# A change to a kernel

A Trainium2 kernel in raw Bass. Each change is traced through the code before it is run; then its result is given, and at the end why.

## The inputs

The reference program's inputs, by name, type and shape:

~~~text
x: float32 [16, 256, 128]
ctx_1024: float32 [16, 64, 128]
L0_attn_gamma: float32 [128]
L0_attn_w_q: float32 [128, 1024]
L0_attn_w_kv: float32 [128, 2048]
L0_attn_null_kv: float32 [16, 4, 64]
L0_attn_q_scale: float32 [64]
L0_attn_k_scale: float32 [64]
L0_attn_w_out: float32 [1024, 128]
L0_xattn_wq: float32 [16, 8, 8]
L0_xattn_bq: float32 [16, 8]
L0_xattn_wk: float32 [16, 8, 8]
L0_xattn_bk: float32 [16, 8]
L0_xattn_wv: float32 [16, 8, 8]
L0_xattn_bv: float32 [16, 8]
L0_xattn_wo: float32 [128, 128]
L0_xattn_bo: float32 [128]
L0_ffn_W1: float32 [8, 512, 128]
L0_ffn_b1: float32 [8, 512]
L0_ffn_W2: float32 [8, 128, 512]
L0_ffn_b2: float32 [8, 128]
~~~

## The kernel

This version passes the check below. Parts that the changes do not touch are left out, as marked.

~~~python
import math
from contextlib import ExitStack
import numpy as np
import concourse.bass as bass
from concourse import mybir
F32 = mybir.dt.float32
F32R = mybir.dt.float32r
ALU = mybir.AluOpType
ACT = mybir.ActivationFunctionType
AX = mybir.AxisListType
P = 128
NB, SEQ = 16, 256
NT = SEQ // P
H, DH = 16, 64
HP = H // 2
HD = H * DH
NULLS = 2
NN = H * NULLS
CTX = 64
XH, XD = 16, 8
XHALF = 8
GROUPS = 8
INTER = 512
OC = INTER // P
EPS = 1e-5
ATTN_SCALE = 8.0
SEED_SCALE = 65536.0
MASKED = 1e30
QK_CHUNKS = 8
V_CHUNKS = 8
QK_DVE, QK_ACT = (), (0, 1, 2, 3, 4, 5, 6, 7)
V_DVE, V_ACT = (2,), (0, 1, 3, 4, 5, 6, 7)
PT_DVE, PT_ACT = (0, 2, 6, 8, 10), (1, 3, 4, 5, 7, 9, 11)
PC = 12
TILE_PC = (4, 8)
XC = 4
def slopes():
    start = 2.0 ** (-2.0 ** (-(math.log2(H) - 3.0)))
    return np.array([start * start ** i for i in range(H)], dtype=np.float32)
class Steps:
    def __init__(self, sem):
        self.sem, self.n = sem, 0
    def mark(self, ins):
        ins.then_inc(self.sem, 1)
        self.n += 1
    def value(self):
        return self.n
    def wait(self, eng):
        eng.wait_ge(self.sem, self.value())
def chunks_to(chunks, n, c):
    return len(chunks) * n + sum(k <= c for k in chunks)
def score_heads(t, c):
    n = 4 if t == 0 else 2
    return [2 * (n * (c // 2) + j) + c % 2 for j in range(n)]
def score_bank(t, c):
    return ((0 if t == 0 else TILE_PC[0]) + c) % 3
def need(eng, sem, value):
    if not (isinstance(value, int) and value <= 0):
        eng.wait_ge(sem, value)
def program(nc, x, ctxT, gamma, w_q, w_kv, wqT, wvT, wout, nk, nvT, q_scale, k_scale,
            xwq, xwk, xwv, xbq, xbk, xbv, xwoT, xbo, w1b, w2T, b2, ident_in, dist_in, nullbias_in,
            hmask_in, hmask2_in, out):
    with ExitStack() as ctx:
        def sb(name, shape, dt=F32):
            return ctx.enter_context(nc.sbuf_tensor(name, shape, dt))
        def sem(name):
            return ctx.enter_context(nc.semaphore(name))
        psS = [ctx.enter_context(nc.psum_tensor(f"psS{k}", [P, 512], F32)) for k in range(3)]
        psT = [ctx.enter_context(nc.psum_tensor(f"psT{k}", [P, 512], F32)) for k in range(2)]
        psJ = [ctx.enter_context(nc.psum_tensor(f"psJ{k}", [P, 512], F32)) for k in range(2)]
        psY_bank = ctx.enter_context(nc.psum_tensor("psY", [P, 512], F32))
        psY = [psY_bank[:, P * t:P * (t + 1)] for t in range(NT)]
        ident = sb("ident", [P, P])
        alibi = sb("alibi", [P, H, SEQ])
        nullbias = sb("nullbias", [P, NT, NN])
        xwide = sb("xwide", [P, XH // 4, 2, 32])
        hmask2 = sb("hmask2", [P, XHALF])
        gam = sb("gam", [P, 1])
        qks2 = sb("qks2", [P, 2])
        kscale = sb("kscale", [P, 1])
        wqk_hi = sb("wqk_hi", [P, 2 * HD], F32R)
        wqk_lo = sb("wqk_lo", [P, 2 * HD], F32R)
        wn_hi = sb("wn_hi", [P, NN], F32R)
        wn_lo = sb("wn_lo", [P, NN], F32R)
        m_hi = sb("m_hi", [P, H * P], F32R)
        m_lo = sb("m_lo", [P, H * P], F32R)
        null_v = sb("null_v", [NN, P])
        nkst = sb("nkst", [NN, 8])
# ... lines 89 to 98 left out
        w12raw = sb("w12raw", [P, 2, P])
        w12 = sb("w12", [P, 2, P])
        xin = sb("xin", [P, NT, P])
        xn = sb("xn", [P, NT, P])
        xnT_hi = [sb(f"xnT_hi{k}", [P, SEQ], F32R) for k in range(2)]
        xnT_lo = [sb(f"xnT_lo{k}", [P, SEQ], F32R) for k in range(2)]
        qk = [[sb(f"qk{k}_{t}", [P, 2 * HD]) for t in range(NT)] for k in range(2)]
        sq = sb("sq", [P, 2 * HD])
# ... lines 107 to 114 left out
        nullmin = sb("nullmin", [P, NT, H])
        qT = sb("qT", [P, HP, SEQ])
        kT = sb("kT", [P, HP, SEQ])
        val = sb("val", [P, NT, H * P])
        xres = sb("xres", [P, NT, P])
# ... lines 120 to 130 left out
        x1b = sb("x1b", [P, NT, P])
        x1T = sb("x1T", [P, SEQ])
        xqT = sb("xqT", [P, SEQ])
        kexp = sb("kexp", [P, XHALF, CTX])
        vexp = [sb(f"vexp{k}", [P, XH // 4, 2, 32]) for k in range(2)]
# ... lines 136 to 143 left out
        x2b = r1
        x2T = x1T
        r3 = r2
        x3 = sb("x3", [P, NT, P])
        LN = ("ln1", "ln2", "ln3", "ln4")
# ... lines 149 to 188 left out
        pv_done = sem("pv_done")
# ... lines 190 to 228 left out
        h2_added = sem("h2_added")
# ... lines 230 to 262 left out
        x2b_ready = sem("x2b_ready")
# ... lines 264 to 267 left out
        def schedule(iteration):
            for i in range(NB):
                iteration(i, i % 2 == 1, (i - 1) // 2)
        def stages(i):
            return i + 3 < NB, i + 2 < NB, i + 1 < NB, i >= 1, i >= 2, 1 <= i < NB - 1
# ... lines 273 to 305 left out
            def ffn_load(g):
                sp.dma_start(w1s[:], w1_dram[:, g]).then_inc(ffn_loaded, 16)
                sp.dma_start(w2s[:], w2_dram[:, g]).then_inc(ffn_loaded, 16)
                sp.dma_start(b2s[:], b2[g]).then_inc(ffn_loaded, 16)
# ... lines 310 to 336 left out
        def _(pe):
            read = {}
            def take(bank, read_by, value):
                if bank in read:
                    need(pe, *read[bank])
                read[bank] = (read_by, value)
            def split_product(dst, hi, lo, whi, wlo):
                pe.matmul(dst, hi, whi, start=True, stop=False)
                pe.matmul(dst, hi, wlo, start=False, stop=False)
                return pe.matmul(dst, lo, whi, start=False, stop=True)
            def turn_null_keys():
                pe.wait_ge(nkrow_ready, 1)
                take('T0', nkT_copied, 1)
                pe.transpose(psT[0][:, 0:NN], nkrow, ident[0:NN, 0:NN]).then_inc(nkT_ready, 1)
            def merged_nulls():
                pe.wait_ge(h_loaded, 16 * 2)
                take('T0', wn_split, 1)
                take('T1', wn_split, 1)
                for h in list(range(0, H, 2)) + list(range(1, H, 2)):
                    r = slice(DH * (h % 2), DH * (h % 2) + DH)
                    mm = pe.matmul(psT[h % 2][:, NULLS * (h // 2):NULLS * (h // 2 + 1)], wqT_s[r, h // 2, :],
                                   nkT[r, NULLS * h:NULLS * (h + 1)], start=True, stop=True)
                mm.then_inc(wn_ready, 1)
            def merged_values(c):
                if c == 0:
                    pe.wait_ge(vo_loaded, 16 * 2)
                take(f'S{c % 2}', m_split, c + 1)
                for j, h in enumerate(score_heads(0, c)):
                    r = slice(DH * (h % 2), DH * (h % 2) + DH)
                    mm = pe.matmul(psS[c % 2][:, P * j:P * (j + 1)], wvT_s[r, h // 2, :],
                                   wout_s[r, h // 2, :], start=True, stop=True)
                mm.then_inc(m_ready, 1)
            def null_values():
                take('T0', nullv_copied, 1)
                for p in range(HP):
                    mm = pe.matmul(psT[0][0:NN, 0:P], nvT_s[:, p, :], wout_s[:, p, :],
                                   start=(p == 0), stop=(p == HP - 1))
                mm.then_inc(nullv_ready, 1)
# ... lines 375 to 388 left out
            def xn_turn(n):
                pe.wait_ge(xn_ready, n + 1)
                take('J0', xnT_split, n + 1)
                for t in range(NT):
                    mm = pe.transpose(psJ[0][:, P * t:P * (t + 1)], xn[:, t, :], ident[:])
                mm.then_inc(xnT_ready, 1)
            def project_qk(n, c):
                if c == 0:
                    pe.wait_ge(xnT_split, n + 1)
                if isinstance(n, int) and n == 0 and c < 4:
                    pe.wait_ge(wsplit_ready, c + 1)
                t, j = c // 4, c % 4
                if c in QK_ACT:
                    take(f'J{c % 2}', qk_copied_act, chunks_to(QK_ACT, n, c))
                else:
                    take(f'J{c % 2}', qk_copied_dve, chunks_to(QK_DVE, n, c))
                tok, col = slice(P * t, P * (t + 1)), slice(512 * j, 512 * (j + 1))
                split_product(psJ[c % 2][:], xnT_hi[n % 2][:, tok], xnT_lo[n % 2][:, tok],
                              wqk_hi[:, col], wqk_lo[:, col]).then_inc(qk_ready, 1)
            def project_nulls(n):
                if isinstance(n, int) and n == 0:
                    pe.wait_ge(wn_split, 1)
                take('J0', nullraw_copied, n + 1)
                for t in range(NT):
                    tok = slice(P * t, P * (t + 1))
                    mm = split_product(psJ[0][:, NN * t:NN * (t + 1)], xnT_hi[n % 2][:, tok], xnT_lo[n % 2][:, tok],
                                       wn_hi[:], wn_lo[:])
                mm.then_inc(nullraw_ready, 1)
            def project_v(n, c):
                t, j = c // 4, c % 4
                if isinstance(n, int) and n == 0 and c < 4:
                    pe.wait_ge(m_split, 2 * (c // 2) + 2)
                if c in V_ACT:
                    take(f'J{c % 2}', v_copied_act, chunks_to(V_ACT, n, c))
                else:
                    take(f'J{c % 2}', v_copied_dve, chunks_to(V_DVE, n, c))
                tok, col = slice(P * t, P * (t + 1)), slice(512 * j, 512 * (j + 1))
                split_product(psJ[c % 2][:], xnT_hi[n % 2][:, tok], xnT_lo[n % 2][:, tok],
                              m_hi[:, col], m_lo[:, col]).then_inc(v_ready, 1)
            def turn_qk(n, c):
                t, half, isk = c // 4, (c // 2) % 2, c % 2
                if half == 0:
                    pe.wait_ge(qk_normed, 2 * NT * n + 2 * t + isk + 1)
                take(f'S{isk}', kT_copied if isk else qT_copied, 2 * NT * n + c // 2 + 1)
                for j in range(4):
                    col = HD * isk + P * (4 * half + j)
                    mm = pe.transpose(psS[isk][:, P * j:P * (j + 1)], qk[n % 2][t][:, col:col + P], ident[:])
                mm.then_inc(qkT_ready, 1)
            def scores(b, t, pair):
                heads, keys = (4, P) if t == 0 else (2, SEQ)
                half = pair if t == 0 else pair // 2
                pe.wait_ge(qT_copied, 2 * NT * b + 2 * t + half + 1)
                pe.wait_ge(kT_copied, 2 * NT * b + 2 * t + half + 1)
                two = (2 * pair, 2 * pair + 1)
                for c in two:
                    before = 4 * c if t == 0 else H + 2 * c
                    take(f'S{score_bank(t, c)}', scores_masked, NT * H * b + before + heads)
                for j in range(heads):
                    for c in two:
                        h = score_heads(t, c)[j]
                        r = slice(DH * (h % 2), DH * (h % 2) + DH)
                        mm = pe.matmul(psS[score_bank(t, c)][:, keys * j:keys * (j + 1)],
                                       qT[r, h // 2, P * t:P * (t + 1)], kT[r, h // 2, 0:keys], start=True, stop=True)
                        if j == heads - 1:
                            mm.then_inc(scores_ready, 1)
            def evacuated(b, c):
                if c in PT_DVE:
                    pe.wait_ge(pT_copied_dve, chunks_to(PT_DVE, b, c))
                else:
                    pe.wait_ge(pT_copied_act, chunks_to(PT_ACT, b, c))
            def turn_probs(b, c):
                t, first = (0, 0) if c < TILE_PC[0] else (1, TILE_PC[0])
                pe.wait_ge(probs_normed, PC * b + c + 1)
                if c in PT_DVE:
                    take(f'T{c % 2}', pT_copied_dve, chunks_to(PT_DVE, b, c))
                else:
                    take(f'T{c % 2}', pT_copied_act, chunks_to(PT_ACT, b, c))
                for j in range(4):
                    blk = 4 * (c - first) + j
                    h, kt = blk // (t + 1), blk % (t + 1)
                    mm = pe.transpose(psT[c % 2][:, P * j:P * (j + 1)], pr[t][:, h, P * kt:P * (kt + 1)], ident[:])
                mm.then_inc(probsT_ready, 1)
            def weigh_values(b, c):
                t, first = (0, 0) if c < TILE_PC[0] else (1, TILE_PC[0])
                last = c if c < TILE_PC[0] else V_CHUNKS - 1
                pe.wait_ge(v_copied_dve, chunks_to(V_DVE, b, last))
                pe.wait_ge(v_copied_act, chunks_to(V_ACT, b, last))
                if c == TILE_PC[0]:
                    pe.wait_ge(y_added, NT * b + 1)
                evacuated(b, c)
                for j in range(4):
                    blk = 4 * (c - first) + j
                    h, kt = blk // (t + 1), blk % (t + 1)
                    mm = pe.matmul(psY[t], pT[c % 4][:, P * j:P * (j + 1)], val[:, kt, P * h:P * (h + 1)],
                                   start=(blk == 0), stop=False)
                mm.then_inc(pv_done, 1)
            def turn_nulls(b, t):
                pe.wait_ge(pnn_ready, NT * b + t + 1)
                take('J1', pnT_copied, NT * b + t + 1)
                pe.transpose(psJ[1][0:NN, 0:P], pnn[:, t, :], ident[:]).then_inc(nullT_ready, 1)
            def weigh_nulls(b, t):
                pe.wait_ge(pnT_copied, NT * b + t + 1)
                pe.matmul(psY[t], pnT[:, t, :], null_v[:], start=False, stop=True).then_inc(y_ready, 1)
            def x1_turn(b):
                pe.wait_ge(x1_ready, b + 1)
                take('T0', x1T_copied, b + 1)
                for t in range(NT):
                    mm = pe.transpose(psT[0][:, P * t:P * (t + 1)], x1[:, t, :], ident[:])
                mm.then_inc(x1T_ready, 1)
            def cross_q(b):
                pe.wait_ge(x1T_copied, b + 1)
                take('T1', xqT_copied, b + 1)
                pe.matmul(psT[1][:, 0:SEQ], xw[:, 0, :], x1T[:], start=True, stop=True).then_inc(xqT_ready, 1)
            def cross_scores(b, t):
                if t == 0:
                    pe.wait_ge(xqT_copied, b + 1)
                    pe.wait_ge(kexp_ready, b + 1)
                for half in range(2):
                    take(f'S{half}', xs_sub, XC * b + 2 * t + half + 1)
                tok = slice(P * t, P * (t + 1))
                for half in range(2):
                    r = slice(DH * half, DH * (half + 1))
                    pe.matmul(psS[half][:], xqT[r, tok], kexp[r, :, :].rearrange("p h k -> p (h k)"),
                              start=True, stop=True).then_inc(xscores_ready, 1)
            def merge_ffn(g):
                pe.wait_ge(ffn_loaded, 48 * (g + 1))
                take('J0', w12raw_copied, 2 * g + 2)
                for c in range(OC):
                    mm = pe.matmul(psJ[0][:, 0:P + 1], w2s[:, c, :], w1s[:, c, :], start=(c == 0), stop=(c == OC - 1))
                mm.then_inc(w12raw_ready, 1)
            def turn_ffn(g):
                pe.wait_ge(w12raw_copied, 2 * g + 2)
                take('J1', w12_copied, g + 1)
                for k in range(2):
                    mm = pe.transpose(psJ[1][:, P * k:P * (k + 1)], w12raw[:, k, :], ident[:])
                mm.then_inc(w12_ready, 1)
            def turn_cross_probs(b, k):
                t, half = k // 2, k % 2
                pe.wait_ge(xprobs_normed, NT * b + t + 1)
                take(f'T{half}', xpT_copied, XC * b + k + 1)
                for j in range(4):
                    p = 4 * half + j
                    mm = pe.transpose(psT[half][:, P * j:P * (j + 1)],
                                      xp[t][:, 2 * p:2 * p + 2, :].rearrange("p h k -> p (h k)"), ident[:])
                mm.then_inc(xprobsT_ready, 1)
            def weigh_cross_values(b, t):
                if t == 0:
                    pe.wait_ge(vexp_ready, b + 1)
                    take('S2', y2_added, b + 1)
                pe.wait_ge(xpT_copied, XC * b + 2 * t + 2)
                for r in range(2):
                    for j in range(XH // 4):
                        mm = pe.matmul(psS[2][32 * j:32 * (j + 1), SEQ + P * t:SEQ + P * (t + 1)], vexp[b % 2][:, j, r, :],
                                       xpT[j // 2][:, P * (2 * (j % 2) + r):P * (2 * (j % 2) + r + 1)],
                                       start=(r == 0), stop=(r == 1))
                mm.then_inc(xpv_done, 1)
            def merge_cross_heads(b):
                pe.wait_ge(xoT_copied, b + 1)
                for t in range(NT):
                    mm = pe.matmul(psS[2][:, P * t:P * (t + 1)], xoT[:, P * t:P * (t + 1)], xwo[:],
                                   start=True, stop=True)
                mm.then_inc(y2_ready, 1)
            def x2_turn(b):
                pe.wait_ge(x2_ready, b + 1)
                take('T0', x2T_copied, b + 1)
                for t in range(NT):
                    mm = pe.transpose(psT[0][:, P * t:P * (t + 1)], x2[:, t, :], ident[:])
                mm.then_inc(x2T_ready, 1)
            def feed_forward(b, g):
                pe.wait_ge(x2T_copied, b + 1)
                pe.wait_ge(w12_copied, g + 1)
                take('T1', h2_added, b + 1)
                for t in range(NT):
                    mm = pe.matmul(psT[1][:, P * t:P * (t + 1)], x2T[:, P * t:P * (t + 1)], w12[:, 0, :],
                                   start=True, stop=True)
                mm.then_inc(h2_ready, 1)
            pe.wait_ge(c_loaded, 16 * 2)
            xn_turn(0)
            for c in range(4):
                project_qk(0, c)
            for c in range(4, QK_CHUNKS):
                project_qk(0, c)
            turn_null_keys()
            merged_values(0)
            merged_values(1)
            merged_nulls()
            merged_values(2)
            merged_values(3)
            null_values()
# ... lines 578 to 580 left out
            def iteration(i, w, g):
                d, f, a, c, e, p = stages(i)
                if i == 0:
                    xn_turn(1)
                scores(i, 0, 0)
                if c:
                    x1_turn(i - 1)
                project_v(i, 0)
                scores(i, 0, 1)
                if c:
                    cross_q(i - 1)
                if i == 0:
                    project_qk(1, 0)
                    project_qk(1, 1)
                project_v(i, 1)
                scores(i, 1, 0)
                if e:
                    x2_turn(i - 2)
                project_v(i, 2)
                if e:
                    feed_forward(i - 2, (i - 2) // 2)
                scores(i, 1, 1)
                project_v(i, 3)
                turn_probs(i, 0)
                turn_probs(i, 1)
                project_v(i, 4)
                scores(i, 1, 2)
                turn_nulls(i, 0)
                weigh_values(i, 0)
                turn_probs(i, 2)
                project_v(i, 5)
                weigh_values(i, 1)
                scores(i, 1, 3)
                turn_probs(i, 3)
                weigh_values(i, 2)
                weigh_values(i, 3)
                weigh_nulls(i, 0)
                if c:
                    cross_scores(i - 1, 0)
                project_v(i, 6)
                project_v(i, 7)
                if i == 0:
                    for k in range(2, QK_CHUNKS):
                        project_qk(1, k)
                    project_nulls(1)
                    context_kv()
                if f:
                    xn_turn(i + 2)
                if c:
                    cross_scores(i - 1, 1)
                turn_probs(i, 4)
                turn_probs(i, 5)
                if f:
                    project_qk(i + 2, 0)
                for k in range(4, PC):
                    weigh_values(i, k)
                    if k + 2 < PC:
                        turn_probs(i, k + 2)
                    if w and k == 5:
                        merge_ffn(g)
                    if a and k in (5, 7):
                        turn_qk(i + 1, k - 5)
                        turn_qk(i + 1, k - 4)
                    if f and k == 6:
                        project_qk(i + 2, 1)
                    if w and k == 7:
                        turn_ffn(g)
                    if f and k == 8:
                        project_qk(i + 2, 2)
                    if k == 9:
                        turn_nulls(i, 1)
                        if f:
                            project_qk(i + 2, 3)
                    if f and k == 10:
                        project_qk(i + 2, 4)
                weigh_nulls(i, 1)
                if c:
                    turn_cross_probs(i - 1, 0)
                    turn_cross_probs(i - 1, 1)
                if f:
                    project_qk(i + 2, 5)
                if a:
                    turn_qk(i + 1, 4)
                    turn_qk(i + 1, 5)
                if c:
                    weigh_cross_values(i - 1, 0)
                    turn_cross_probs(i - 1, 2)
                    turn_cross_probs(i - 1, 3)
# ... lines 669 to 671 left out
                if f:
                    project_qk(i + 2, 6)
                if c:
                    weigh_cross_values(i - 1, 1)
                if f:
                    project_qk(i + 2, 7)
                if c:
                    merge_cross_heads(i - 1)
# ... lines 680 to 699 left out
        def _(dve):
            steps = Steps(dve_step)
            def wait_apart(semaphore, value):
                if not isinstance(value, int):
                    value = dve.to_reg(value)
                dve.wait_ge(xin_loaded, 16)
                dve.wait_ge(semaphore, value)
            def ln_begin(name, src, tiles, count):
                for t in tiles:
                    steps.mark(dve.bn_stats(st[name][:, t, :], src[:, t, :]))
                wait_apart(dve_step, steps.value())
                for t in tiles:
                    steps.mark(dve.bn_aggr(mv[name][:, t, :], st[name][:, t, :]))
                steps.wait(dve)
                a, z = tiles[0], tiles[-1] + 1
                dve.tensor_scalar(ve[name][:, a:z], mv[name][:, a:z, 1], EPS, None, ALU.add).then_inc(var_ready[name], 1)
            def newton(y0, v, tmp, res, half):
                steps.mark(dve.tensor_tensor(tmp, y0, y0, ALU.mult))
                steps.wait(dve)
                steps.mark(dve.scalar_tensor_tensor(out=tmp, in0=tmp, scalar=-half, in1=v, op0=ALU.mult, op1=ALU.mult))
                steps.wait(dve)
                return dve.scalar_tensor_tensor(out=res, in0=tmp, scalar=1.5, in1=y0, op0=ALU.add, op1=ALU.mult)
# ... lines 722 to 732 left out
            def scale_rows():
                dve.wait_ge(s_loaded, 16 * 4)
                dve.scalar_tensor_tensor(out=kscale[:], in0=qks2[:, 0:1], scalar=-ATTN_SCALE * SEED_SCALE,
                                         in1=qks2[:, 1:2], op0=ALU.mult, op1=ALU.mult).then_inc(kscale_ready, 1)
            def split_wqk(c):
                dve.wait_ge(wq_loaded if c < 2 else wk_loaded, 16)
                col = slice(512 * c, 512 * (c + 1))
                steps.mark(dve.tensor_copy(wqk_hi[:, col], wqk_raw[:, col]))
                steps.wait(dve)
                dve.tensor_tensor(wqk_lo[:, col], wqk_raw[:, col], wqk_hi[:, col].bitcast(F32),
                                  ALU.subtract).then_inc(wsplit_ready, 1)
# ... lines 744 to 753 left out
            def norm_null_keys():
                dve.wait_ge(nkseed_ready, 1)
                steps.mark(newton(nkst[:, 3:4], nkst[:, 1:2], nkst[:, 4:5], nkst[:, 5:6], 0.5 * SEED_SCALE))
                steps.wait(dve)
                steps.mark(dve.scalar_tensor_tensor(out=nkrow[:, 0:DH], in0=nkrow[:, 0:DH], scalar=nkst[:, 5:6],
                                                    in1=nksc[:, 0:DH], op0=ALU.mult, op1=ALU.mult))
                steps.wait(dve)
                dve.tensor_copy(nkrow[:, DH:2 * DH], nkrow[:, 0:DH]).then_inc(nkrow_ready, 1)
# ... lines 762 to 773 left out
            def split_m(c):
                dve.wait_ge(m_ready, c + 1)
                hi, lo = (m[:].rearrange("p (c r d) -> p c r d", r=2, d=P)[:, 4 * (c // 2):4 * (c // 2) + 4, c % 2, :]
                          for m in (m_hi, m_lo))
                ps = psS[c % 2][:].rearrange("p (c d) -> p c d", d=P)
                steps.mark(dve.tensor_copy(hi, ps))
                steps.wait(dve)
                dve.tensor_tensor(lo, ps, hi.bitcast(F32), ALU.subtract).then_inc(m_split, 1)
            def copy_null_v():
                dve.wait_ge(nullv_ready, 1)
                dve.tensor_copy(null_v[:], psT[0][0:NN, 0:P]).then_inc(nullv_copied, 1)
            def ln1_begin(n):
                dve.wait_ge(xin_loaded, 16 * (n + 1))
                ln_begin("ln1", xin, (0, 1), n + 1)
            def ln1_end(n):
                ln_end("ln1", xin, xn, (0, 1), n + 1).then_inc(xn_ready, 1)
            def split_xnT(n):
                dve.wait_ge(xnT_ready, n + 1)
                steps.mark(dve.tensor_scalar(xnT_hi[n % 2][:], psJ[0][:, 0:SEQ], gam[:], None, ALU.mult))
                steps.wait(dve)
                dve.scalar_tensor_tensor(out=xnT_lo[n % 2][:], in0=psJ[0][:, 0:SEQ], scalar=gam[:],
                                         in1=xnT_hi[n % 2][:].bitcast(F32), op0=ALU.mult,
                                         op1=ALU.subtract).then_inc(xnT_split, 1)
            def sum_squares(n, t, half):
                dve.wait_ge(qk_squared, 2 * (NT * n + t) + half + 1)
                steps.mark(dve.tensor_reduce(ssq[:, t, H * half:H * (half + 1)],
                                             sq[:, HD * half:HD * (half + 1)].rearrange("p (h d) -> p h d", d=DH),
                                             AX.X, ALU.add))
            def floor_squares(t):
                steps.wait(dve)
                dve.tensor_scalar(ssq[:, t, :], ssq[:, t, :], 1e-24, None, ALU.max).then_inc(ssq_ready, 1)
            def norms(n, t):
                dve.wait_ge(qkseed_ready, NT * n + t + 1)
                need(dve, qk_normed, 2 * NT * (n - 1) + 2 * (t + 1) if n else 0)
                newton(seedq[:, t, :], ssq[:, t, :], newt[:, t, :], rn[:, t, :], 0.5 * SEED_SCALE).then_inc(rn_ready, 1)
# ... lines 809 to 820 left out
            def copy_qk(n, c):
                t, j = c // 4, c % 4
                dve.wait_ge(qk_ready, QK_CHUNKS * n + c + 1)
                dve.tensor_copy(qk[n % 2][t][:, 512 * j:512 * (j + 1)], psJ[c % 2][:]).then_inc(qk_copied_dve, 1)
            def copy_v(n, c):
                dve.wait_ge(v_ready, V_CHUNKS * n + c + 1)
                dve.tensor_copy(val[:, c // 4, 512 * (c % 4):512 * (c % 4) + 512], psJ[c % 2][:]).then_inc(v_copied_dve, 1)
            def copy_qT(n, k):
                t, half = k // 2, k % 2
                dve.wait_ge(qkT_ready, 4 * NT * n + 2 * k + 1)
                dve.tensor_copy(qT[:, 4 * half:4 * half + 4, P * t:P * (t + 1)],
                                psS[0][:].rearrange("p (c k) -> p c k", c=4)).then_inc(qT_copied, 1)
            def mask_scores(b, t, chunks):
                keys = P if t == 0 else SEQ
                for c in chunks:
                    wait_apart(scores_ready, PC * b + (0 if t == 0 else TILE_PC[0]) + c + 1)
                    for j, h in enumerate(score_heads(t, c)):
                        dve.tensor_tensor_reduce(pr[t][:, h, :], psS[score_bank(t, c)][:, keys * j:keys * (j + 1)],
                                                 alibi[:, h, SEQ - keys:SEQ], 1.0, nullmin[:, t, h:h + 1],
                                                 ALU.add, ALU.min, nmin[:, t, h:h + 1]).then_inc(scores_masked, 1)
            def null_shift(b, t):
                dve.wait_ge(scores_masked, NT * H * b + H * (t + 1))
                dve.tensor_tensor(nulld[:, t, :].rearrange("p (h n) -> p h n", n=NULLS),
                                  nmin[:, t, :].unsqueeze(2).broadcast_to([P, H, NULLS]),
                                  nullneg[:, t, :].rearrange("p (h n) -> p h n", n=NULLS),
                                  ALU.subtract).then_inc(nulld_ready, 1)
            def denominators(b, t):
                dve.wait_ge(pn_ready, NT * b + t + 1)
                steps.mark(dve.tensor_reduce(den[:, t, :], dparts[:, t], AX.X, ALU.add))
                steps.wait(dve)
                dve.reciprocal(rden[:, t, :], den[:, t, :]).then_inc(rden_ready, 1)
                dve.wait_ge(rden_ready, NT * b + t + 1)
                dve.tensor_tensor(pnn[:, t, :].rearrange("p (h n) -> p h n", n=NULLS), dparts[:, t, :, 1:1 + NULLS],
                                  rden[:, t, :].unsqueeze(2).broadcast_to([P, H, NULLS]),
                                  ALU.mult).then_inc(pnn_ready, 1)
            def copy_pT(b, c):
                dve.wait_ge(probsT_ready, PC * b + c + 1)
                need(dve, pv_done, PC * b + c - 3)
                if c < 2:
                    need(dve, xpv_done, NT * (b - 1))
                dve.tensor_copy(pT[c % 4][:], psT[c % 2][:]).then_inc(pT_copied_dve, 1)
            def add_y(b, t):
                dve.wait_ge(y_ready, NT * b + t + 1)
                if t == 0:
                    dve.wait_ge(xres_loaded, 16 * (b + 1))
                dve.tensor_tensor(r1[:, t, :], psY[t], xres[:, t, :], ALU.add).then_inc(y_added, 1)
            def ln2_begin(b):
                dve.wait_ge(y_added, NT * (b + 1))
                ln_begin("ln2", r1, (0, 1), b + 1)
            def ln2_end(b):
                need(dve, x1b_ready, b)
                ln_end("ln2", r1, x1, (0, 1), b + 1).then_inc(x1_ready, 1)
            def shape_of_pairs():
                dve.memset(xwide[:], 0.0).then_inc(xwide_ready, 1)
                dve.wait_ge(xwide_ready, 1)
                for r in range(2):
                    for half in range(2):
                        at = XD * (2 * r + half)
                        dve.memset(xwide[CTX * half:CTX * (half + 1), :, r, at:at + XD], 1.0).then_inc(xwide_ready, 1)
            def cross_shift(b, k):
                t, half = k // 2, k % 2
                hs = slice(8 * half, 8 * half + 8)
                dve.wait_ge(xscores_ready, XC * b + k + 1)
                s = psS[half][:].rearrange("p (h k) -> p h k", h=8)
                steps.mark(dve.tensor_reduce(xmax[:, t, hs], s, AX.X, ALU.max))
                steps.wait(dve)
                dve.tensor_tensor(xp[t][:, hs, :], s, xmax[:, t, hs].unsqueeze(2).broadcast_to([P, 8, CTX]),
                                  ALU.subtract).then_inc(xs_sub, 1)
            def cross_denominators(b, t):
                dve.wait_ge(xexp_done, NT * b + t + 1)
                steps.mark(dve.tensor_reduce(xden[:, t, :], xp[t][:], AX.X, ALU.add))
                steps.wait(dve)
                dve.reciprocal(xrden[:, t, :], xden[:, t, :]).then_inc(xrden_ready, 1)
            def add_y2(b):
                dve.wait_ge(y2_ready, b + 1)
                dve.wait_ge(x1b_ready, b + 1)
                dve.tensor_tensor(r2[:], psS[2][:, 0:SEQ].rearrange("p (t d) -> p t d", t=NT), x1b[:],
                                  ALU.add).then_inc(y2_added, 1)
            def ln3_begin(b):
                dve.wait_ge(y2_added, b + 1)
                ln_begin("ln3", r2, (0, 1), b + 1)
            def ln3_end(b):
                ln_end("ln3", r2, x2, (0, 1), b + 1).then_inc(x2_ready, 1)
            def add_h2(b):
                dve.wait_ge(h2_ready, b + 1)
                dve.wait_ge(x2b_ready, b + 1)
                dve.tensor_tensor(r3[:], psT[1][:, 0:SEQ].rearrange("p (t d) -> p t d", t=NT), x2b[:],
                                  ALU.add).then_inc(h2_added, 1)
                dve.wait_ge(h2_added, b + 1)
                ln_begin("ln4", r3, (0, 1), b + 1)
            def ln4_end(b):
                need(dve, stored, 16 * b)
                ln_end("ln4", r3, x3, (0, 1), b + 1).then_inc(x3_ready, 1)
            ln1_begin(0)
            ln1_end(0)
            split_wqk(0)
            split_xnT(0)
            split_wqk(1)
            split_wqk(2)
            split_wqk(3)
            null_squares()
            norm_null_keys()
# ... lines 923 to 947 left out
            def iteration(i, w, g):
# ... lines 949 to 953 left out
                if p:
                    sum_squares(i + 1, 1, 0)
                need(dve, probsT_ready, PC * (i - 1) + TILE_PC[0])
                mask_scores(i, 0, (0, 1))
                if p:
# ... lines 959 to 963 left out
                null_shift(i, 0)
                if e:
                    ln3_end(i - 2)
                if p:
                    norms(i + 1, 1)
                if i == 0:
                    ln1_begin(2)
                    ln1_end(2)
                need(dve, probsT_ready, PC * i)
                for k in range(8):
                    mask_scores(i, 1, (k,))
                    if k == 1:
                        denominators(i, 0)
                    if k == 2:
                        copy_v(i, 2)
                        if e:
                            add_h2(i - 2)
                    if k == 3:
                        copy_pT(i, 0)
                    if k == 4 and e:
                        ln4_end(i - 2)
                    if k == 5:
                        copy_pT(i, 2)
                null_shift(i, 1)
                denominators(i, 1)
                if c:
                    cross_shift(i - 1, 0)
                    cross_shift(i - 1, 1)
                if i == 0:
                    sum_squares(1, 0, 0)
                    sum_squares(1, 0, 1)
                    floor_squares(0)
                    sum_squares(1, 1, 0)
                    norms(1, 0)
                    sum_squares(1, 1, 1)
                    floor_squares(1)
                    norms(1, 1)
                if f:
                    split_xnT(i + 2)
                if c:
                    cross_shift(i - 1, 2)
# ... lines 1005 to 1047 left out
            cross_denominators(b, 1)
            add_h2(b - 1)
            ln4_end(b - 1)
            dve.wait_ge(x3_ready, b)
            add_y2(b)
            ln3_begin(b)
            ln3_end(b)
            add_h2(b)
            ln4_end(b)
        @block.scalar
        def _(act):
            steps = Steps(act_step)
            act.preload_act_table_set("natural_log_exp_and_others")
            def rsqrt_seed(v, tmp, res, scale):
                steps.mark(act.activation(tmp, v, ACT.Ln, scale=scale))
                steps.wait(act)
                return act.activation(res, tmp, ACT.Exp, scale=-0.5)
            def ln_seed(name, tiles, count):
                act.wait_ge(var_ready[name], count)
                a, z = tiles[0], tiles[-1] + 1
                rsqrt_seed(ve[name][:, a:z], lv[name][:, a:z], sd[name][:, a:z], 1.0).then_inc(seed_ready[name], 1)
            def null_keys_seed():
                act.wait_ge(nkssq_ready, 1)
                rsqrt_seed(nkst[:, 1:2], nkst[:, 2:3], nkst[:, 3:4], SEED_SCALE).then_inc(nkseed_ready, 1)
            def make_alibi(heads):
                act.wait_ge(a_loaded, 16)
                for h in heads:
                    act.activation(alibi[:, h, :], dist, ACT.Copy, scale=float(slopes()[h])).then_inc(alibi_ready, 1)
            def copy_nkT():
                act.wait_ge(nkT_ready, 1)
                act.activation(nkT[:], psT[0][:, 0:NN], ACT.Copy).then_inc(nkT_copied, 1)
            def context_kv():
                act.wait_ge(g_loaded, 16 * 14)
# ... lines 1081 to 1088 left out
            def copy_qk(n, c):
                t, j = c // 4, c % 4
                act.wait_ge(qk_ready, QK_CHUNKS * n + c + 1)
                act.activation(qk[n % 2][t][:, 512 * j:512 * (j + 1)], psJ[c % 2][:], ACT.Copy).then_inc(qk_copied_act, 1)
            def square_qk(n, t, half):
                act.wait_ge(qk_copied_act, chunks_to(QK_ACT, n, 4 * t + 2 * half + 1))
                act.wait_ge(qk_copied_dve, chunks_to(QK_DVE, n, 4 * t + 2 * half + 1))
                if half == 0:
                    need(act, ssq_ready, NT * n + t)
                col = slice(HD * half, HD * (half + 1))
                act.activation(sq[:, col], qk[n % 2][t][:, col], ACT.Square).then_inc(qk_squared, 1)
            def qk_seed(n, t):
                act.wait_ge(ssq_ready, NT * n + t + 1)
                rsqrt_seed(ssq[:, t, :], lnq[:, t, :], seedq[:, t, :], SEED_SCALE).then_inc(qkseed_ready, 1)
            def copy_nullraw(n):
                act.wait_ge(nullraw_ready, n + 1)
                need(act, nulls_scored, n)
                act.activation(nullraw[:].rearrange("p t n -> p (t n)"), psJ[0][:, 0:NT * NN],
                               ACT.Copy).then_inc(nullraw_copied, 1)
            def copy_v(n, c):
                act.wait_ge(v_ready, V_CHUNKS * n + c + 1)
                act.activation(val[:, c // 4, 512 * (c % 4):512 * (c % 4) + 512], psJ[c % 2][:],
                               ACT.Copy).then_inc(v_copied_act, 1)
            def copy_kT(n, k):
                t, half = k // 2, k % 2
                act.wait_ge(qkT_ready, 4 * NT * n + 2 * k + 2)
                act.activation(kT[:, 4 * half:4 * half + 4, P * t:P * (t + 1)],
                               psS[1][:].rearrange("p (c k) -> p c k", c=4), ACT.Copy,
                               scale=kscale[:]).then_inc(kT_copied, 1)
            def exponentials(b, t, chunks):
                for c in chunks:
                    for j, h in enumerate(score_heads(t, c)):
                        act.wait_ge(scores_masked, NT * H * b + H * t + len(score_heads(t, c)) * c + j + 1)
                        act.activation(pr[t][:, h, :], pr[t][:, h, :], ACT.Exp, bias=nmin[:, t, h:h + 1], scale=-1.0,
                                       accum_out=dparts[:, t, h, 0:1]).then_inc(exp_done, 1)
            def null_exponentials(b, t):
                act.wait_ge(nulld_ready, NT * b + t + 1)
                act.activation(dparts[:, t, :, 1:1 + NULLS], nulld[:, t, :].rearrange("p (h n) -> p h n", n=NULLS),
                               ACT.Exp).then_inc(pn_ready, 1)
            def copy_pnT(b, t):
                act.wait_ge(nullT_ready, NT * b + t + 1)
                act.activation(pnT[:, t, :], psJ[1][0:NN, 0:P], ACT.Copy).then_inc(pnT_copied, 1)
            def copy_pT(b, c):
                act.wait_ge(probsT_ready, PC * b + c + 1)
                need(act, pv_done, PC * b + c - 3)
                if c < 2:
                    need(act, xpv_done, NT * (b - 1))
                act.activation(pT[c % 4][:], psT[c % 2][:], ACT.Copy).then_inc(pT_copied_act, 1)
            def copy_x1T(b):
                act.wait_ge(x1T_ready, b + 1)
                act.activation(x1T[:], psT[0][:, 0:SEQ], ACT.Copy).then_inc(x1T_copied, 1)
            def copy_xqT(b):
                act.wait_ge(xqT_ready, b + 1)
                act.activation(xqT[:], psT[1][:, 0:SEQ], ACT.Identity, bias=xb[:, 0:1]).then_inc(xqT_copied, 1)
            def cross_exponentials(b, t):
                act.wait_ge(xs_sub, XC * b + 2 * (t + 1))
                act.activation(xp[t][:], xp[t][:], ACT.Exp, scale=float(XD) ** -0.5).then_inc(xexp_done, 1)
            def copy_xoT(b):
                act.wait_ge(xpv_done, NT * (b + 1))
                act.activation(xoT[:], psS[2][:, SEQ:2 * SEQ], ACT.Identity, bias=xb[:, 2:3]).then_inc(xoT_copied, 1)
            def copy_w12raw(g):
                act.wait_ge(w12raw_ready, g + 1)
                act.activation(w12raw[:, 0, :], psJ[0][:, 0:P], ACT.Copy).then_inc(w12raw_copied, 1)
                act.activation(w12raw[:, 1, :], psJ[0][:, P:P + 1].broadcast_to([P, P]), ACT.Identity,
                               bias=b2s[:]).then_inc(w12raw_copied, 1)
            def copy_w12(g):
                act.wait_ge(w12_ready, g + 1)
                act.activation(w12[:].rearrange("p a d -> p (a d)"), psJ[1][:, 0:2 * P], ACT.Copy).then_inc(w12_copied, 1)
            def copy_xpT(b, k):
                act.wait_ge(xprobsT_ready, XC * b + k + 1)
                need(act, xpv_done, NT * b + k // 2)
                act.wait_ge(pv_done, min(PC * (b + 2), PC * NB))
                act.activation(xpT[k % 2][:], psT[k % 2][:], ACT.Copy).then_inc(xpT_copied, 1)
            def copy_x2T(b):
                act.wait_ge(x2T_ready, b + 1)
                act.activation(x2T[:], psT[0][:, 0:SEQ], ACT.Copy).then_inc(x2T_copied, 1)
            ln_seed("ln1", (0, 1), 1)
            make_alibi(range(8))
            copy_qk(0, 0)
# ... lines 1168 to 1185 left out
            for k in range(2 * NT):
                copy_kT(0, k)
            ln_seed("ln1", (0, 1), 2)
            def iteration(i, w, g):
                d, f, a, c, e, p = stages(i)
# ... lines 1191 to 1198 left out
                copy_v(i, 1)
                if p:
                    qk_seed(i + 1, 1)
                if e:
                    ln_seed("ln3", (0, 1), i - 1)
                if c:
                    copy_xqT(i - 1)
                exponentials(i, 0, (2, 3))
                null_exponentials(i, 0)
                if i == 0:
                    ln_seed("ln1", (0, 1), 3)
                exponentials(i, 1, (0,))
                if e:
                    copy_x2T(i - 2)
                exponentials(i, 1, (1, 2))
                if e:
                    ln_seed("ln4", (0, 1), i - 1)
                copy_v(i, 3)
                exponentials(i, 1, (3,))
                copy_v(i, 4)
                copy_pnT(i, 0)
                copy_pT(i, 1)
                exponentials(i, 1, (4, 5))
                copy_v(i, 5)
                copy_pT(i, 3)
                exponentials(i, 1, (6, 7))
                null_exponentials(i, 1)
                copy_v(i, 6)
                copy_v(i, 7)
                if i == 0:
                    copy_qk(1, 2)
                    copy_qk(1, 3)
                    square_qk(1, 0, 0)
                    square_qk(1, 0, 1)
                    for k in range(4, QK_CHUNKS):
                        copy_qk(1, k)
                    copy_nullraw(1)
                    qk_seed(1, 0)
                    square_qk(1, 1, 0)
                    square_qk(1, 1, 1)
                    qk_seed(1, 1)
                    context_kv()
                if c:
                    cross_exponentials(i - 1, 0)
                copy_pT(i, 4)
                copy_pT(i, 5)
                if c:
                    cross_exponentials(i - 1, 1)
                if f:
                    copy_qk(i + 2, 0)
                if d:
                    ln_seed("ln1", (0, 1), i + 4)
                copy_pT(i, 7)
                if w:
                    copy_w12raw(g)
                if a:
                    copy_kT(i + 1, 0)
                if f:
                    copy_qk(i + 2, 1)
                if a:
                    copy_kT(i + 1, 1)
                copy_pT(i, 9)
                if w:
                    copy_w12(g)
                if f:
                    copy_qk(i + 2, 2)
                copy_pT(i, 11)
                copy_pnT(i, 1)
                if f:
                    square_qk(i + 2, 0, 0)
                    copy_qk(i + 2, 3)
                    copy_qk(i + 2, 4)
                    square_qk(i + 2, 0, 1)
                if c:
                    copy_xpT(i - 1, 0)
                    copy_xpT(i - 1, 1)
                ln_seed("ln2", (0, 1), i + 1)
                if f:
                    copy_qk(i + 2, 5)
                if a:
                    copy_kT(i + 1, 2)
                if f:
                    qk_seed(i + 2, 0)
# ... lines 1282 to 1296 left out
            b = NB - 1
            ln_seed("ln3", (0, 1), b)
            copy_x1T(b)
            copy_xqT(b)
            cross_exponentials(b, 0)
            copy_x2T(b - 1)
            cross_exponentials(b, 1)
            ln_seed("ln4", (0, 1), b)
            for k in range(XC):
                copy_xpT(b, k)
            copy_xoT(b)
            ln_seed("ln3", (0, 1), NB)
            copy_x2T(b)
            ln_seed("ln4", (0, 1), NB)
        @block.gpsimd
        def _(pool):
            def norm_qk(n, t):
                pool.wait_ge(rn_ready, NT * n + t + 1)
                for k in range(2):
                    v = qk[n % 2][t][:, HD * k:HD * (k + 1)].rearrange("p (h d) -> p h d", d=DH)
                    pool.tensor_tensor(v, v, rn[:, t, H * k:H * (k + 1)].unsqueeze(2).broadcast_to([P, H, DH]),
                                       ALU.mult).then_inc(qk_normed, 1)
            def norm_probs(b, t):
                pool.wait_ge(exp_done, NT * H * b + H * (t + 1))
                pool.wait_ge(rden_ready, NT * b + t + 1)
                heads = 4 if t == 0 else 2
                for c in range(TILE_PC[t]):
                    hs = slice(heads * c, heads * (c + 1))
                    pool.tensor_tensor(pr[t][:, hs, :], pr[t][:, hs, :],
                                       rden[:, t, hs].unsqueeze(2).broadcast_to([P, heads, P * (t + 1)]),
                                       ALU.mult).then_inc(probs_normed, 1)
            def norm_cross(b):
                for t in range(NT):
                    pool.wait_ge(xrden_ready, NT * b + t + 1)
                    pool.tensor_tensor(xp[t][:], xp[t][:], xrden[:, t, :].unsqueeze(2).broadcast_to([P, XH, CTX]),
                                       ALU.mult).then_inc(xprobs_normed, 1)
            def spread_keys(b):
                col = slice(CTX * b, CTX * (b + 1))
                if b == 0:
                    pool.wait_ge(kvx_copied, 2)
                need(pool, xscores_ready, XC * b)
                pool.tensor_tensor(kexp[:], hmask2[:].unsqueeze(2).broadcast_to([P, XHALF, CTX]),
                                   kTx[:, col].unsqueeze(1).broadcast_to([P, XHALF, CTX]),
                                   ALU.mult).then_inc(kexp_ready, 1)
# ... lines 1341 to 1349 left out
            def x1_plus_bias(b):
                pool.wait_ge(x1_ready, b + 1)
                need(pool, y2_added, b)
                pool.tensor_tensor(x1b[:], x1[:], bo[:].unsqueeze(1).broadcast_to([P, NT, P]),
                                   ALU.add).then_inc(x1b_ready, 1)
            def x2_plus_bias(b, g):
                pool.wait_ge(x2_ready, b + 1)
                pool.wait_ge(w12_copied, g + 1)
                need(pool, h2_added, b)
                pool.tensor_tensor(x2b[:], x2[:], w12[:, 1:2, :].broadcast_to([P, NT, P]),
                                   ALU.add).then_inc(x2b_ready, 1)
# ... lines 1361 to 1388 left out
def kernel(x, ctx_1024, L0_attn_gamma, L0_attn_w_q, L0_attn_w_kv, L0_attn_null_kv, L0_attn_q_scale,
# ... lines 1390 to 1393 left out
    def pairs(w):
        return w.reshape(HP, P, w.shape[1]).transpose(1, 0, 2)
    def block_diagonal(w):
        w = np.asarray(w)
        m = np.zeros((P, P), w.dtype)
        for h in range(XH):
            m[XD * h:XD * (h + 1), XD * h:XD * (h + 1)] = w[h].T
        return m
    def halves_twice(m):
        m = m.reshape(m.shape[0], 2, DH)
        return np.concatenate([m, m], axis=2)
# ... lines 1405 to 1447 left out
    args = {n: nc.dram_tensor(n, a.shape, mybir.dt.from_np(a.dtype), kind="ExternalInput").ap()
            for n, a in arrays.items()}
    out = nc.dram_tensor("out", (NB, SEQ, P), F32, kind="ExternalOutput").ap()
# ... lines 1451 to 1454 left out
~~~

## The check

Each version is built for the chip and then run in the instruction-level simulator with its race detector on. The run must end, and the outputs must be finite and agree with the reference within bounds. A version can fail by a data race, a semaphore race, a deadlock, NaN or inf, wrong values, a read of memory that it has not written, or a refusal by the build. The simulator fills memory that was never written with NaN and refuses most reads of bytes that still belong to an earlier tile. The race detector takes semaphore waits and drains, with what follows from them, as order. Queue order serves between TensorE's matmuls and transposes, except in the row-tile case below; on another engine it does not order a compute instruction's write after an earlier compute instruction's read, whatever the distance. It also counts as data races, when nothing orders them, two engines on one PSUM bank and 32-partition quadrant, reads included; two matmuls from different row tiles of one tiling mode into one bank and quadrant; and two Pool instructions in which different Q7 cores both read or both write the same 16 partitions, the cores being counted from each operand's start partition. A wait on an engine's compute instruction covers its earlier compute instructions. Most reads of SBUF or PSUM bytes last written under another tensor's name are refused, padding included.

## Change 1, to the kernel above

~~~diff
--- before.py
+++ after.py
@@ -70,6 +70,7 @@
         psJ = [ctx.enter_context(nc.psum_tensor(f"psJ{k}", [P, 512], F32)) for k in range(2)]
         psY_bank = ctx.enter_context(nc.psum_tensor("psY", [P, 512], F32))
         psY = [psY_bank[:, P * t:P * (t + 1)] for t in range(NT)]
+        psH = psY_bank[:, SEQ:2 * SEQ]
         ident = sb("ident", [P, P])
         alibi = sb("alibi", [P, H, SEQ])
         nullbias = sb("nullbias", [P, NT, NN])
@@ -557,9 +558,9 @@
             def feed_forward(b, g):
                 pe.wait_ge(x2T_copied, b + 1)
                 pe.wait_ge(w12_copied, g + 1)
-                take('T1', h2_added, b + 1)
+                take('H', h2_added, b + 1)
                 for t in range(NT):
-                    mm = pe.matmul(psT[1][:, P * t:P * (t + 1)], x2T[:, P * t:P * (t + 1)], w12[:, 0, :],
+                    mm = pe.matmul(psH[:, P * t:P * (t + 1)], x2T[:, P * t:P * (t + 1)], w12[:, 0, :],
                                    start=True, stop=True)
                 mm.then_inc(h2_ready, 1)
             pe.wait_ge(c_loaded, 16 * 2)
@@ -597,9 +598,9 @@
                 if e:
                     x2_turn(i - 2)
                 project_v(i, 2)
+                scores(i, 1, 1)
                 if e:
                     feed_forward(i - 2, (i - 2) // 2)
-                scores(i, 1, 1)
                 project_v(i, 3)
                 turn_probs(i, 0)
                 turn_probs(i, 1)
@@ -630,6 +631,7 @@
                     cross_scores(i - 1, 1)
                 turn_probs(i, 4)
                 turn_probs(i, 5)
+                turn_nulls(i, 1)
                 if f:
                     project_qk(i + 2, 0)
                 for k in range(4, PC):
@@ -647,10 +649,8 @@
                         turn_ffn(g)
                     if f and k == 8:
                         project_qk(i + 2, 2)
-                    if k == 9:
-                        turn_nulls(i, 1)
-                        if f:
-                            project_qk(i + 2, 3)
+                    if f and k == 9:
+                        project_qk(i + 2, 3)
                     if f and k == 10:
                         project_qk(i + 2, 4)
                 weigh_nulls(i, 1)
@@ -904,7 +904,7 @@
             def add_h2(b):
                 dve.wait_ge(h2_ready, b + 1)
                 dve.wait_ge(x2b_ready, b + 1)
-                dve.tensor_tensor(r3[:], psT[1][:, 0:SEQ].rearrange("p (t d) -> p t d", t=NT), x2b[:],
+                dve.tensor_tensor(r3[:], psH.rearrange("p (t d) -> p t d", t=NT), x2b[:],
                                   ALU.add).then_inc(h2_added, 1)
                 dve.wait_ge(h2_added, b + 1)
                 ln_begin("ln4", r3, (0, 1), b + 1)
@@ -976,16 +976,16 @@
                         denominators(i, 0)
                     if k == 2:
                         copy_v(i, 2)
-                        if e:
-                            add_h2(i - 2)
                     if k == 3:
                         copy_pT(i, 0)
                     if k == 4 and e:
-                        ln4_end(i - 2)
+                        add_h2(i - 2)
                     if k == 5:
                         copy_pT(i, 2)
                 null_shift(i, 1)
                 denominators(i, 1)
+                if e:
+                    ln4_end(i - 2)
                 if c:
                     cross_shift(i - 1, 0)
                     cross_shift(i - 1, 1)
@@ -1211,8 +1211,6 @@
                 if e:
                     copy_x2T(i - 2)
                 exponentials(i, 1, (1, 2))
-                if e:
-                    ln_seed("ln4", (0, 1), i - 1)
                 copy_v(i, 3)
                 exponentials(i, 1, (3,))
                 copy_v(i, 4)
@@ -1220,6 +1218,8 @@
                 copy_pT(i, 1)
                 exponentials(i, 1, (4, 5))
                 copy_v(i, 5)
+                if e:
+                    ln_seed("ln4", (0, 1), i - 1)
                 copy_pT(i, 3)
                 exponentials(i, 1, (6, 7))
                 null_exponentials(i, 1)
@@ -1242,6 +1242,7 @@
                     cross_exponentials(i - 1, 0)
                 copy_pT(i, 4)
                 copy_pT(i, 5)
+                copy_pnT(i, 1)
                 if c:
                     cross_exponentials(i - 1, 1)
                 if f:
@@ -1263,7 +1264,6 @@
                 if f:
                     copy_qk(i + 2, 2)
                 copy_pT(i, 11)
-                copy_pnT(i, 1)
                 if f:
                     square_qk(i + 2, 0, 0)
                     copy_qk(i + 2, 3)
~~~

### Trace

1. Hunks in order.
- `psH = psY_bank[:, SEQ:2 * SEQ]`: a view of columns 256..511 of the psY bank.
- `feed_forward`: output moves from `psT[1]` to `psH`; `take('T1', ...)` becomes `take('H', ...)`.
- PE loop: `scores(i, 1, 1)` now precedes `feed_forward(i - 2)`.
- PE loop: `turn_nulls(i, 1)` moves from k == 9 to just after `turn_probs(i, 5)` (J1, pnn_ready).
- PE k == 9: only `project_qk(i + 2, 3)` remains.
- `add_h2`: reads `psH` instead of `psT[1]`.
- DVE loop: `add_h2(i - 2)` moves from k == 2 to k == 4; `ln4_end(i - 2)` moves from k == 4 to after `denominators(i, 1)`.
- ACT: `ln_seed("ln4")` moves to after `copy_v(i, 5)`.
- ACT: `copy_pnT(i, 1)` moves to after `copy_pT(i, 5)`.

2. The view. `psY = [psY_bank[:, P * t:P * (t + 1)] ...]` covers columns 0..255, and psH covers 256..511. The bytes are disjoint and 256 fp32 fit, but both lie in one 2 KiB bank and all four quadrants. DVE reads PSUM legally, and `add_h2` has one PSUM input and one SBUF input (`x2b`). The matmuls write all 256 columns before `h2_ready`, so no unwritten read follows.

3. Accumulation bits. Does `start=True` on psH wipe an open psY group? The Trainium skill's PSUM page says that a first matmul clears bits over the whole bank in the written quadrants. In iteration i, `feed_forward(i - 2)` follows `weigh_nulls(i - 1, 1)`, which ended the last group, and precedes `weigh_values(i, 0)`, which opens the next with `start=(blk == 0)`. TensorE lands its writes in issue order, so no group is open. The two psH matmuls do not accumulate. No wrong sum here.

4. psH write against the older DVE reads of psY. At i = 2, could `feed_forward(0, 0)` overlap `add_y(1, 1)` reading psY[1]? Its `take('H', h2_added, 1)` finds no earlier entry and waits for nothing. However `x1_turn(1)` came earlier on PE with `pe.wait_ge(x1_ready, 2)`. x1_ready comes from `ln2_end(1)`, after `ln2_begin(1)`, which has `dve.wait_ge(y_added, NT * (b + 1))` = 4. Both psY reads are therefore finished. At i = 3, `take('H', ...)` also waits h2_added >= 1. This side is ordered.

5. The other side: which wait keeps the next psY writes off `add_h2`'s psH read? Take i = 2, b = 0. The read is `dve.tensor_tensor(r3[:], psH..., x2b[:], ALU.add).then_inc(h2_added, 1)`, now at k == 4. PE issues, after feed_forward: `project_v(2, 3)`, `turn_probs(2, 0)`, `turn_probs(2, 1)`, `project_v(2, 4)`, `scores(2, 1, 2)`, `turn_nulls(2, 0)`, `weigh_values(2, 0)`. The waits among them:
- `turn_probs(2, 1)`: `take('T1', ...)`. Earlier, T1 was last recorded by feed_forward with h2_added, which held PE until add_h2 had read. Now the last T1 user is `cross_q(1)`, so this take waits xqT_copied. The h2_added wait has gone from here.
- `turn_probs(2, 0)`: T0 was taken by `x2_turn(0)`, wait x2T_copied; it also waits probs_normed 25, from Pool after `denominators(2, 0)`, DVE k == 1.
- `project_v(2, 4)`: J0 was last taken by chunk 2, in V_DVE, so v_copied_dve >= 3, meaning `copy_v(2, 2)` at DVE k == 2.
- `scores(2, 1, 2)`: chunks 4 and 5, banks (4+4)%3 = 2 and (4+5)%3 = 0. The earlier users are chunk 1 and chunk 2. The larger wait is scores_masked 32·2+16+4+2 = 86, reached by mask k == 2.
- `turn_nulls(2, 0)`: pnn_ready 5 (DVE k == 1) and J1's v_copied_act from chunk 3.
- `weigh_values(2, 0)`: `last = c` = 0, so v_copied_dve >= 2 and v_copied_act >= 15. `if c == TILE_PC[0]` is false, so no y_added wait. `evacuated(2, 0)`: chunk 0 is in PT_DVE, so pT_copied_dve >= 11.

6. Where is that eleventh increment relative to add_h2? The DVE loop has `if k == 3: copy_pT(i, 0)` and then `if k == 4 and e: add_h2(i - 2)`. The copy is the increment, and add_h2 comes after it, behind `mask_scores(2, 1, (4,))`. A wait on copy_pT covers earlier DVE work only. So `weigh_values(2, 0)` has no wait reaching past DVE k == 3, and nothing on the DVE side before add_h2 waits on pv_done for that chunk: add_h2 waits only h2_ready and x2b_ready. The mask of k == 4 waits on the scores of chunk 4, which PE issued before weigh_values(2, 0). Both sides can thus be active together.

7. `weigh_values(2, 1)` waits on ACT's `copy_pT(2, 1)`, which needs `probsT_ready` and precedes `exponentials(i, 1, (4, 5))`, so no add_h2 is implied there either. Only `weigh_values(2, 2)`, through `copy_pT(i, 2)` at k == 5, is ordered after add_h2. Chunks 0 and 1 write psY[0], columns 0..127, partitions 0..127, unordered with a DVE read of columns 256..511 of the same bank. The PSUM page names TensorE write with VectorE read on one bank and quadrant as a collision even at disjoint columns, and the stated check counts it as a race.

8. Could a deadlock come earlier? ACT waits for `var_ready` ln4 after `copy_v(i, 5)`; DVE reaches add_h2 after mask k == 4, fed by `scores(i, 1, 2)`, which needs only masks up to k == 2. feed_forward needs `copy_x2T`, before `exponentials(i, 1, (1, 2))`. Then `denominators(i, 1)` needs `null_exponentials(i, 1)`, after that ln_seed. No cycle appears in the printed lines; the Pool iteration is left out.

9. Moved null turn: `turn_nulls(i, 1)` waits pnn_ready 2i+2 from `denominators(i, 1)`, which probs_normed for `turn_probs(i, 4)` already required through rden_ready. ACT's order pT 4, pT 5, pnT 1, qk 0 matches PE's. J1's next user `project_qk(i + 2, 1)` waits pnT_copied. This closes.

10. Moved ln4_end: r3 is r2, and in the printed part only cross_shift follows; later iteration lines are left out, and nothing rests on them.

11. Forecast: the unordered pair of step 6 exists from i = 2 in every iteration, whatever the timing, and is met before anything else found. A PSUM bank race between `weigh_values(i, 0)` and `add_h2(i - 2)` is expected.

Verdict before the run: it fails with a data race (chance of passing: 4 in 100).

### Result

The version failed with a data race.

~~~text
PsumBankConflict: PSUM bank conflict (core 0): DVE READ(psY) and the earlier PE WRITE(psY) both use PSUM bank 7, partitions 0-31, and nothing orders them: the earlier instruction is PE instruction #721 and engine DVE is only synchronized with PE instructions through #715.
Prior Instruction I-1310 :  PE Matmult out=[dt.float32@psY_set:[[512, 128], [1, 128]]] in=[dt.float32@val_set+384:[[4096, 128], [1, 128]], dt.float32@pT0_set+384:[[512, 128], [1, 128]]] start_tensor_calc=False stop_tensor_calc=False tile_size=(128, 128) tile_position=(0, 0)  update:S[pv_done]++1
Current Instruction I-7706 : DVE TensorTensor wait:S[x2b_ready]>=1 out=[dt.float32@r2_set:[[256, 128], [1, 256]]] in=[dt.float32@psY_set+256:[[512, 128], [1, 256]], dt.float32@r1_set:[[256, 128], [1, 256]]] op=AluOpType.add  update:S[h2_added]++1
~~~

## Trying a fix

Step 6 found it. `x2b_ready` >= 1 and `psY_set+256` mark add_h2(0). PE #721, with `pT0_set+384` and `val_set+384`, is the j = 3 matmul of weigh_values(2, 0). #715 fits chunk 4's last score. PE needs the `h2_added` wait that left with T1.

~~~diff
--- before.py
+++ after.py
@@ -475,4 +475,6 @@
                 pe.wait_ge(v_copied_dve, chunks_to(V_DVE, b, last))
                 pe.wait_ge(v_copied_act, chunks_to(V_ACT, b, last))
+                if c == 0:
+                    need(pe, h2_added, b - 1)
                 if c == TILE_PC[0]:
                     pe.wait_ge(y_added, NT * b + 1)
~~~

For b >= 2 the wait asks for the increment of add_h2(b - 2), number b - 1; for b = 0 and 1 `need` skips it. DVE reaches that add after scores(b, 1, 2) and turn_probs(b, 0), both earlier on PE, so no printed cycle forms. Later psY chunks follow in PE order. The moved ln4_end and the left-out Pool, SP and tail lines remain the risk, which looks small. Chance of passing: 88 in 100.

The patched version passed the check.

The run confirms that `need(pe, h2_added, b - 1)` orders the pair and that no deadlock follows in the whole kernel, left-out lines included; the patched version was not run on a chip. It cures the fault with real order. It keeps every hunk. TensorE issues in order, so the wait holds `weigh_values(i, 0)` and all that PE issues after it, `turn_probs(i, 2)` and `project_v(i, 5)` among them, until `add_h2(i - 2)` has read psH.

## Why change 1 failed

The deciding rule is the check's: two engines on one PSUM bank and quadrant need an order, disjoint columns included. The Trainium skill's PSUM page says such overlap raises PSUM_COLLISION and corrupts reads, so a run on a chip would be harmed if the two overlap. In the passing kernel the sum lay in `psT[1]`, another bank, and `take('T1', ...)` in `turn_probs` waited for h2_added.

The trace in hindsight. The forecast was right, by the true cause. Step 6 decided it, and the counts of step 5 that it rests on recount correctly: 25, 3, 86, 5, 2, 15 and 11.

Step 10 is false where it says "in the printed part only cross_shift follows"; the printed loop also has `split_xnT(i + 2)` there, and the `i == 0` block. Neither touches r2, so the verdict stands.

Step 9 is too broad where it names `project_qk(i + 2, 1)` as J1's next user: `f` is false at i = 14 and 15. In the printed code the next user is then `project_v(15, 1)` after i = 14, and `turn_ffn(7)` at i = 15. Each waits for pnT_copied through its `take('J1', ...)`, so the order holds.

Step 8 leaves the Pool iteration open, and the first result showed only that the conflict was met first. The patched version ran to its end with psH and all the moved calls in place, which supports steps 3, 4, 8 and 9.

To carry over. When a result moves into free columns of a PSUM bank that is already in use, check the order between each access to the new columns and every access by another engine to that bank and quadrant, before it and after it, reads and disjoint columns included. Look also for waits that were lost with the old bank.
